# A change to a kernel

A Trainium2 kernel in raw Bass. Each change is traced through the code before it is run; then its result is given, and at the end why.

## The inputs

From the reference program:

~~~python
kernel_name = 'mk_conv_preact_d2_conv_nhwc768_r2_d5494c'
~~~

The reference program's inputs, by name, type and shape:

~~~text
x: float32 [32, 14, 14, 384]
L0_conv_Wx: float32 [1152, 384]
L0_conv_bx: float32 [1152]
L0_conv_Wh: float32 [1152, 384]
L0_conv_bh: float32 [1152]
L0_conv_Wp: float32 [384, 384]
L1_conv_in_proj_w: float32 [384, 384]
L1_conv_conv_w: float32 [192, 1, 3, 3]
L1_conv_conv_b: float32 [192]
L1_conv_x_proj_w: float32 [4, 56, 192]
L1_conv_dt_projs_w: float32 [4, 192, 24]
L1_conv_dt_projs_b: float32 [4, 192]
L1_conv_A_logs: float32 [768, 16]
L1_conv_Ds: float32 [768]
L1_conv_out_norm_g: float32 [192]
L1_conv_out_norm_b: float32 [192]
L1_conv_out_proj_w: float32 [384, 192]
~~~

## The kernel

This version passes the check below. Parts that the changes do not touch are left out, as marked.

~~~python
from contextlib import ExitStack
import concourse.bass as bass
from concourse import mybir
F32 = mybir.dt.float32
BF16 = mybir.dt.bfloat16
ALU = mybir.AluOpType
ACT = mybir.ActivationFunctionType
B, H, W, C = 32, 14, 14, 384
T = H * W
KC = C // 128
R_BANK, Z_BANK, N_BANK = 0, 2, 4
NJ = 4
CJ = C // NJ
SEQ = KC * B
G3 = 3 * CJ
GN = 12
PAIRS = B // 2
DI = C // 2
N = 16
R = 24
K4 = 4
T2 = 2 * T
TC = 3 * T
GRP = 12
GC = 4 * T
RING = 6
HALF_C = GC // 2
DEC = 3
KS = (0, 2, 1, 3)
CHUNK = 16 * T
EPS = 1e-5
UNROLL = 32
A_LOG_MAX = 88.72
SMALL = 0.022
P_CW, P_CB, P_DTB, P_AL, P_DS, P_G, P_B = 0, 9, 10, 14, 78, 82, 83
NP = 84
def build(nc, x_seq, x_pair, wx, wh, bx, bh, wp, win, par, xproj, dtproj, wout, out):
    x1_dram = nc.dram_tensor("x1_dram", [PAIRS, 128, KC * T2], F32)
    z_dram = nc.dram_tensor("z_dram", [PAIRS, 128, TC], F32)
    xc_dram = nc.dram_tensor("xc_dram", [PAIRS, 128, TC], F32)
    b_by_state = nc.dram_tensor("b_by_state", [K4, N, 2, T], F32)
    b_by_image = nc.dram_tensor("b_by_image", [K4, 2, N, T], F32)
    with ExitStack() as ctx:
        def sb(name, shape, dt=F32):
            return ctx.enter_context(nc.sbuf_tensor(name, shape, dt))
        def sem(name):
            return ctx.enter_context(nc.semaphore(name))
# ... lines 48 to 52 left out
        par01 = sb("par01", [128, NP])
        par2 = sb("par2", [128, NP])
# ... lines 55 to 104 left out
        ps = ctx.enter_context(nc.psum_tensor("ps", [128, 8, 512], F32))
        seq = arena[:, :].rearrange("p (c t) -> p c t", t=T)
        used = [0]
        def carve(cols):
            a = arena[:, used[0]:used[0] + cols]
            used[0] += cols
            return a
# ... lines 112 to 126 left out
        poly = carve(TC)
        z_fin = carve(TC)
        y_hw = carve(TC)
        y_wh = carve(TC)
        yc = carve(TC)
        ysq = carve(TC)
        rs = carve(TC)
        o_sb = xhat[:, :, :]
        assert used[0] <= T * SEQ
        s = {n: sem(n) for n in (
# ... lines 137 to 139 left out
            "st_done", "a_gn", "a_g1", "a_g2", "a_std", "a_rstd",
            "xs_tmp", "x_ready", "xpart_done", "h_ready", "r_pre_ready", "n_pre_ready", "z_pre_ready", "blocks_ready", "r_ready", "z_gate_ready", "rh_ready", "pre_ready", "tanh_ready", "mix_step",
            "hnat_ready", "hist_done",
            "xin_ready", "yproj_ready", "x1_ready", "x1_spilled", "stats_ready", "gn_step", "g1_ready",
            "g2_ready", "rstd_ready", "xhat_ready", "inproj_whole", "inproj_ready", "pad_ready", "z_ready",
            "conv01_step", "conv2_step", "xc_ready", "z_spilled", "xc_spilled",
            "xc_loaded", "xt_ready", "bc_ready", "xdbl_ready", "resid_ready", "mid_ready", "parts_ready",
            "dt_ready", "dt_read", "soft_step", "series_step", "choice_ready", "log_ready", "delta_ready", "du_ready",
            "b_ready", "c_ready", "decay_ready", "drive_ready", "scan_done", "readout_ready", "reduced",
            "y_drained", "centred", "yc_ready", "ysq_ready", "var_ready", "rstd2_step", "norm_step", "gated",
            "oproj_ready", "o_ready", "out_stored", "fin_z", "fin_x1",
            "b_spilled", "b_chunk0", "b_chunk1", "b_chunk2", "skipped")}
        convs = ((pad01, conv01_out, 2 * H + 1, par01, s["conv01_step"]), (pad2, conv2_out, H, par2, s["conv2_step"]))
        def conv_taps(eng, i, taps):
            for tap in taps:
                for pad, conv, rows, table, step in convs:
                    win_ = pad[:, tap // 3:tap // 3 + rows, tap % 3:tap % 3 + W]
                    dst = conv[:, 0:rows, :]
                    wv = table[:, P_CW + tap:P_CW + tap + 1]
                    if tap == 0:
                        ins = eng.tensor_scalar(dst, win_, wv, table[:, P_CB:P_CB + 1], ALU.mult, ALU.add)
                    else:
                        eng.wait_ge(step, i * 9 + tap)
                        ins = eng.scalar_tensor_tensor(dst, win_, wv, dst, ALU.mult, ALU.add)
                    ins.then_inc(step, 1)
        def two_images(rows):
            return rows.rearrange("p (b r) w -> p b r w", b=2)[:, :, 0:H, :]
        def group_aps(g):
            if g < 8:
                return (lambda a: a[:, 0:T2].unsqueeze(1).broadcast_to([128, 2, T2]),
                        lambda bank: ps[:, bank:bank + 2, 0:T2],
                        lambda a: a.rearrange("p (m c) -> p m c", m=2))
            return (lambda a: a[:, T2:TC].unsqueeze(1).unsqueeze(1).broadcast_to([128, 2, 2, T]),
                    lambda bank: ps[:, bank:bank + 2, 0:T2].rearrange("p m (q t) -> p m q t", q=2),
                    lambda a: a.rearrange("p (m q t) -> p m q t", m=2, q=2))
        def half_cols(hf):
            return slice(hf * HALF_C, (hf + 1) * HALF_C)
        block = ctx.enter_context(nc.Block())
        PARAM_LOADS, LATE_LOADS = 6 + 2 * NJ, 8
        NQ = 4
        QUARTER = SEQ // NQ
        @block.sync
        def _(sp):
# ... lines 183 to 207 left out
            def load_x(i):
                sp.wait_ge(s["xin_ready"], i * 16)
                sp.dma_start(flat(x_in), dram(x_pair, i)).then_inc(s["xin_ready"], 16)
            def spill_z(i):
                sp.wait_ge(s["z_ready"], i * 2 + 2)
                sp.dma_start(dram(z_dram, i), z_out[:, :]).then_inc(s["z_spilled"], 16)
            def spill_xc(i):
                sp.wait_ge(s["xc_ready"], i * 2 + 2)
                sp.dma_start(dram(xc_dram, i), xc_out[:, :]).then_inc(s["xc_spilled"], 16)
            def spill_a(i):
                sp.wait_ge(s["x1_ready"], i + 1)
                sp.wait_ge(s["x1_spilled"], i * 16)
                sp.dma_start(dram(x1_dram, i), flat(x1)).then_inc(s["x1_spilled"], 16)
# ... lines 221 to 235 left out
            def spill_b(P, k):
                sp.wait_ge(s["xdbl_ready"], P * 2 + 2)
                for img in range(2):
                    sp.dma_start(b_by_state[k][:, img, :], xdbl[N * img:N * img + N, 0:T]).then_inc(s["b_spilled"], 16)
                sp.dma_start(b_by_image[k].rearrange("i n t -> (i n) t"), xdbl[0:2 * N, 0:T]).then_inc(s["b_spilled"], 16)
# ... lines 241 to 260 left out
            def fin_loads(i):
                sp.dma_start(z_fin, dram(z_dram, i)).then_inc(s["fin_z"], 16)
                sp.dma_start(flat(x1), dram(x1_dram, i)).then_inc(s["fin_x1"], 16)
            def next_x(i):
                sp.wait_ge(s["skipped"], i + 1)
                sp.dma_start(xc, dram(xc_dram, i + 1)).then_inc(s["xc_loaded"], 16)
            def store(i):
                sp.wait_ge(s["o_ready"], i * 3 + 3)
                sp.dma_start(dram(out, i), o_sb.rearrange("p a b -> p (a b)")).then_inc(s["out_stored"], 16)
            def pair(i, head, last):
                for st in range(K4):
                    ahead = not (last and st == K4 - 1)
                    P1, k1 = i * 4 + (st + 1), KS[(st + 1) % K4]
                    if ahead:
                        spill_b(P1, k1)
                        spread_b(P1, k1, 0)
                    if st == 1 and not last:
                        next_x(i)
                    if ahead:
                        spread_b(P1, k1, 1)
                    if st == 3 and not head:
                        store(i - 1)
                    if ahead:
                        spread_b(P1, k1, 2)
                    if st == 3:
                        if not head:
                            sp.wait_ge(s["out_stored"], i * 16)
                        fin_loads(i)
# ... lines 289 to 295 left out
        def _(pool):
# ... lines 297 to 325 left out
            def norm(t, p, first=False):
                if not first:
                    pool.wait_ge(s["x_ready"], t)
                pool.tensor_tensor(x_tmp[:, :], tok(t), gmean[:, :], ALU.subtract).then_inc(s["xs_tmp"], 1)
                pool.wait_ge(s["xs_tmp"], t + 1)
                if not first:
                    pool.wait_ge(s["xpart_done"], t - 1)
                pool.tensor_tensor(x_cur[:, p, :], x_tmp[:, :], grstd[:, :], ALU.mult).then_inc(s["x_ready"], 1)
            def tok(t):
                return seq[:, :, bass.ds(t, 1)].rearrange("p c o -> p (c o)") if not isinstance(t, int) else seq[:, :, t]
            def keep(t, p):
                pool.wait_ge(s["h_ready"], t + 2)
                pool.tensor_copy(tok(t), h_t[:, p, :]).then_inc(s["hist_done"], 1)
# ... lines 339 to 348 left out
            def rstd_c(i):
                pool.wait_ge(s["gn_step"], i * 8 + 7)
                pool.tensor_tensor(grstd[:, 0:6], gsum[:, 0:6], neg_half[:, 0:6], ALU.pow
                    ).then_inc(s["rstd_ready"], 1)
# ... lines 353 to 356 left out
            def resid_of(P, st):
                pool.wait_ge(s["xdbl_ready"], P * 2 + 2)
                pool.tensor_tensor(resid[0:96, :], xdbl[0:96, T:T2], bcs[st][0:96, :], ALU.subtract
                    ).then_inc(s["resid_ready"], 1)
            def low_parts(P, st):
                pool.wait_ge(s["mid_ready"], P * 2 + 2)
                pool.tensor_tensor(bcs[st][64:96, :], resid[64:96, :], midt[64:96, :], ALU.subtract
                    ).then_inc(s["parts_ready"], 1)
                pool.wait_ge(s["parts_ready"], P + 1)
            def delta_step(n, P, k, b, early=False):
                if n == 0:
                    pool.wait_ge(s["soft_step"], P * 4 + 3)
                    pool.tensor_tensor(poly, poly, soft, ALU.mult).then_inc(s["series_step"], 1)
                elif n == 1:
                    pool.wait_ge(s["soft_step"], P * 4 + 4)
                    pool.wait_ge(s["series_step"], P * 2 + 1)
                    pool.tensor_tensor(poly, poly, lnp, ALU.subtract).then_inc(s["series_step"], 1)
                elif n == 2:
                    pool.wait_ge(s["series_step"], P * 2 + 2)
                    pool.tensor_tensor(lnp, lnp, relu, ALU.add).then_inc(s["log_ready"], 1)
                elif n == 3:
                    pool.wait_ge(s["choice_ready"], P + 1)
                    pool.wait_ge(s["log_ready"], P + 1)
                    if not early:
                        pool.wait_ge(s["decay_ready"], (P - 1) * (2 * GRP))
                    pool.tensor_tensor(delta[b], lnp, poly, ALU.add).then_inc(s["delta_ready"], 1)
                else:
                    pool.wait_ge(s["delta_ready"], P + 1)
                    if not early:
                        pool.wait_ge(s["drive_ready"], (P - 1) * GRP)
                    pool.tensor_tensor(du[b], delta[b], xt if k % 2 else xc, ALU.mult).then_inc(s["du_ready"], 1)
            def drive(P, st, g, G, early):
                dux, _, view = group_aps(g)
                b = st % 2
                if g == 0:
                    pool.wait_ge(s["du_ready"], P + 1)
                if g % 4 == 0:
                    pool.wait_ge(s[f"b_chunk{g // 4}"], P * 16 + 16 if g < 8 else P * 32 + 32)
                if not early:
                    pool.wait_ge(s["reduced"], G - (RING - 1))
                src = b_chunk[g // 4][:, g % 4 * GC:(g % 4 + 1) * GC]
                pool.tensor_tensor(view(hb[(st * GRP + g) % RING]), dux(du[b]), view(src), ALU.mult
                    ).then_inc(s["drive_ready"], 1)
            pool.wait_ge(s["xc_loaded"], 16)
            resid_of(0, 0)
            low_parts(0, 0)
            for n in range(5):
                delta_step(n, 0, 0, 0, True)
            def pair(i, head, last):
                for st in range(K4):
                    P = i * 4 + st
                    P1, n1, k1 = i * 4 + (st + 1), (st + 1) % K4, KS[(st + 1) % K4]
                    ahead = not (last and st == K4 - 1)
                    for g in range(GRP):
                        drive(P, st, g, i * (K4 * GRP) + (st * GRP + g), head and st * GRP + g < RING)
                        if not ahead:
                            continue
                        if g == 0:
                            resid_of(P1, n1)
                        if g == 3:
                            pool.wait_ge(s["drive_ready"], i * (K4 * GRP) + (st * GRP + g + 1))
                            low_parts(P1, n1)
                        if 6 <= g < 11:
                            delta_step(g - 6, P1, k1, n1 % 2, head and st == 0)
            pair(0, True, False)
            with nc.Fori(1, PAIRS - 1, engines=[pool.engine], hint_back_edge=True) as i:
                pair(i, False, False)
            pair(PAIRS - 1, False, True)
        @block.vector
        def _(dve):
            dve.memset(series_bias[:, :], -(3.0 ** 0.5) / 4.0).then_inc(s["const_ready"], 1)
            dve.memset(h_nat[:, :], 0.0).then_inc(s["const_ready"], 1)
            dve.memset(h_t[:, 1, :], 0.0).then_inc(s["h_ready"], 1)
            dve.memset(blocks[:, :], 0.0).then_inc(s["blocks_ready"], 1)
            dve.wait_ge(s["blocks_ready"], 1)
            for j in range(NJ):
                dve.memset(blocks[32 * j:32 * j + 32, 32 * j:32 * j + 32], 1.0).then_inc(s["blocks_ready"], 1)
            dve.memset(bc_w[:, :, :, :, :], 0.0).then_inc(s["bcw_step"], 1)
# ... lines 435 to 495 left out
            dve.wait_ge(s["a_gn"], 5)
            dve.tensor_reduce(gsum[:, :], dev[:, :, :], mybir.AxisListType.X, ALU.add).then_inc(s["a_gn"], 1)
            dve.wait_ge(s["setup_step"], 10)
            dve.wait_ge(s["ident_ready"], 1)
# ... lines 500 to 567 left out
            def deviations(i):
# ... lines 569 to 578 left out
                dve.wait_ge(s["gn_step"], i * 8 + 5)
                dve.tensor_tensor(gsum[:, 0:6], dv[:, :, 0], dv[:, :, 1], ALU.add).then_inc(s["gn_step"], 1)
            def variance(i):
                dve.wait_ge(s["g2_ready"], i + 1)
                dve.tensor_scalar(gsum[:, 0:6], ps[:, 7, 0:6], 1.0 / T, EPS, ALU.mult, ALU.add
                    ).then_inc(s["gn_step"], 1)
            def shift(i):
                dve.wait_ge(s["rstd_ready"], i + 1)
                dve.scalar_tensor_tensor(gmean[:, 0:6], gmean[:, 0:6], -1.0, grstd[:, 0:6], ALU.mult, ALU.mult
                                         ).then_inc(s["gn_step"], 1)
            def convolve(i, taps, first=False):
                if taps[0] == 0:
                    dve.wait_ge(s["pad_ready"], i * 2 + 2)
                    if not first:
                        dve.wait_ge(s["xc_ready"], i * 2)
                conv_taps(dve, i, taps)
# ... lines 595 to 599 left out
            def norm_and_convolve(i, first=False):
                add_and_stats(i)
                if not first:
                    convolve(i - 2, range(4, 6))
                deviations(i)
                if not first:
                    convolve(i - 2, range(6, 9))
                variance(i)
                convolve(i - 1, range(0, 2), first)
                shift(i)
                convolve(i - 1, range(2, 4))
# ... lines 611 to 617 left out
            def scan(st, g, hf, G):
# ... lines 619 to 624 left out
                if KS[st] < 2:
                    dve.tensor_tensor_scan(h, ps[:, bank, 0:HALF_C], h, 0.0, ALU.mult, ALU.add
                        ).then_inc(s["scan_done"], 1)
                else:
                    dve.tensor_tensor_scan(h[:, ::-1], ps[:, bank, 1:HALF_C + 1][:, ::-1], h[:, ::-1], 0.0, ALU.mult, ALU.add
                                           ).then_inc(s["scan_done"], 1)
            def read_out(st, g, G):
                _, bank, view = group_aps(g)
                h = view(hb[(st * GRP + g) % RING])
                dve.wait_ge(s["scan_done"], G * 2 + 2)
                dve.wait_ge(s["c_ready"], G + 1)
                dve.tensor_tensor(h, h, bank(3), ALU.mult).then_inc(s["readout_ready"], 1)
            def gate(i):
                dve.wait_ge(s["rstd2_step"], i * 3 + 3)
                dve.wait_ge(s["fin_z"], i * 16 + 16)
                for lo, hi, table in ((0, T2, par01), (T2, TC, par2)):
                    dve.scalar_tensor_tensor(yc[:, lo:hi], yc[:, lo:hi], table[:, P_G:P_G + 1], rs[:, lo:hi],
                                             ALU.mult, ALU.mult).then_inc(s["norm_step"], 1)
                dve.wait_ge(s["norm_step"], i * 2 + 2)
                for lo, hi, table in ((0, T2, par01), (T2, TC, par2)):
                    dve.scalar_tensor_tensor(yc[:, lo:hi], yc[:, lo:hi], table[:, P_B:P_B + 1], z_fin[:, lo:hi],
                                             ALU.add, ALU.mult).then_inc(s["gated"], 1)
            def choose(P):
                dve.wait_ge(s["series_step"], P * 2 + 2)
                dve.scalar_tensor_tensor(poly, soft, SMALL, poly, ALU.is_lt, ALU.mult
                    ).then_inc(s["choice_ready"], 1)
            def pair(i, head, last):
                for st in range(K4):
                    for g in range(GRP):
                        G = i * (K4 * GRP) + (st * GRP + g)
                        for hf in range(2):
                            scan(st, g, hf, G)
                        read_out(st, g, G)
                        if g == 8 and not (last and st == K4 - 1):
                            choose(i * K4 + (st + 1))
                        if (st, g) == (1, 11) and not head:
                            gate(i - 1)
            choose(0)
            pair(0, True, False)
            with nc.Fori(1, PAIRS - 1, engines=[dve.engine], hint_back_edge=True) as i:
                pair(i, False, False)
            pair(PAIRS - 1, False, True)
            gate(PAIRS - 1)
        @block.scalar
        def _(act):
            act.wait_ge(s["params_in"], 16 * PARAM_LOADS)
            act.wait_ge(s["bcw_step"], 1)
            stage = x1[:, :, :].rearrange("p a b -> p (a b)")
            n56 = K4 * (R + 2 * N)
            for rows, tile, img, col in ((slice(0, 128), 0, 0, 0), (slice(0, 128), 1, 1, 0),
                                         (slice(0, 64), 2, 0, n56), (slice(64, 128), 2, 1, n56)):
                src = stage[rows, col:col + n56].rearrange("p (k m) -> p k m", k=K4)
# ... lines 677 to 689 left out
            def step(t, p):
                act.wait_ge(s["r_pre_ready"], t + 1)
                act.activation(r_gate[:, :], ps[:, R_BANK + p, 0:CJ], ACT.Sigmoid).then_inc(s["r_ready"], 1)
                act.wait_ge(s["z_pre_ready"], t + 1)
                act.activation(z_gate[:, :], ps[:, Z_BANK + p, 0:CJ], ACT.Sigmoid).then_inc(s["z_gate_ready"], 1)
                act.wait_ge(s["pre_ready"], t + 1)
                act.activation(cand[:, :], cand_pre[:, :], ACT.Tanh).then_inc(s["tanh_ready"], 1)
# ... lines 697 to 714 left out
            def conv_silu(i, first=False):
                if not first:
                    act.wait_ge(s["xc_spilled"], i * 16)
                act.wait_ge(s["conv2_step"], i * 9 + 9)
                act.activation(xc_out[:, T2:TC], conv2_out[:, :, :].rearrange("p h w -> p (h w)"), ACT.Silu
                    ).then_inc(s["xc_ready"], 1)
                act.wait_ge(s["conv01_step"], i * 9 + 9)
                act.activation(xc_out[:, 0:T2].rearrange("p (b h w) -> p b h w", b=2, h=H), two_images(conv01_out[:, :, :]), ACT.Silu
                    ).then_inc(s["xc_ready"], 1)
            def normalise(i, first=False):
                act.wait_ge(s["gn_step"], i * 8 + 8)
                if not first:
                    act.wait_ge(s["inproj_ready"], i)
                for c in range(6):
                    v = (slice(None), c // 2, slice(c % 2 * T, c % 2 * T + T))
                    act.activation(xhat[v], x1[v], ACT.Identity, scale=grstd[:, c:c + 1], bias=gmean[:, c:c + 1]
                                   ).then_inc(s["xhat_ready"], 1)
# ... lines 732 to 745 left out
            def turn(i):
                act.wait_ge(s["xc_loaded"], i * 16 + 16)
                act.activation(xt.rearrange("p (r w h) -> p r h w", r=3, w=W),
                               xc.rearrange("p (r h w) -> p r h w", r=3, h=H), ACT.Copy
                                   ).then_inc(s["xt_ready"], 1)
            def read_bc(P, st, first=False):
                act.wait_ge(s["bc_ready"], P * 2 + 2)
                if not first:
                    act.wait_ge(s["dt_ready"], P * 2)
                    act.wait_ge(s["resid_ready"], P)
                    act.wait_ge(s["b_spilled"], P * 48)
                act.activation(xdbl[:, :], ps[:, 7, 0:T2], ACT.Copy).then_inc(s["xdbl_ready"], 1)
                act.activation(bcs[st][0:96, :], ps[0:96, 7, T:T2], ACT.Copy).then_inc(s["xdbl_ready"], 1)
            def mid_parts(P, st):
                act.wait_ge(s["resid_ready"], P + 1)
                act.activation(bcs[st][32:64, :], resid[32:64, :], ACT.Copy).then_inc(s["mid_ready"], 1)
                act.activation(midt[64:96, :], resid[64:96, :], ACT.Copy).then_inc(s["mid_ready"], 1)
            def softplus(P, k, part, first=False):
                act.wait_ge(s["dt_ready"], P * 2 + (part + 1))
                if not first and part == 0:
                    act.wait_ge(s["delta_ready"], P)
                lo, hi, table = ((0, T2, par01), (T2, TC, par2))[part]
                bias = table[:, P_DTB + k:P_DTB + k + 1]
                act.activation(soft[:, lo:hi], ps[:, 7, 0:hi - lo], ACT.Abs, bias=bias).then_inc(s["dt_read"], 1)
                act.activation(relu[:, lo:hi], ps[:, 7, 0:hi - lo], ACT.Relu, bias=bias).then_inc(s["dt_read"], 1)
            def series(P, part):
                if part == 0:
                    act.wait_ge(s["dt_read"], P * 4 + 4)
                    act.activation(soft, soft, ACT.Exp, scale=-1.0).then_inc(s["soft_step"], 1)
                    act.wait_ge(s["soft_step"], P * 4 + 1)
                    act.activation(poly, soft, ACT.Square, scale=3.0 ** -0.5, bias=series_bias[:, 0:1]
                        ).then_inc(s["soft_step"], 1)
                else:
                    act.wait_ge(s["soft_step"], P * 4 + 2)
                    act.activation(poly, poly, ACT.Copy, bias=13.0 / 16.0).then_inc(s["soft_step"], 1)
                    act.activation(lnp, soft, ACT.Ln, bias=1.0).then_inc(s["soft_step"], 1)
            def decays(P, st, g, hf, H, early=False):
                k, b = KS[st], st % 2
# ... lines 784 to 790 left out
                if g < 8:
                    src = delta[b][:, 0:T2].rearrange("p (r t) -> p r t", r=2)[:, :, lo:lo + T - 1]
                    c = k * N + 2 * g + hf
                    ins = act.activation(r, src, ACT.Exp, scale=a01[:, c:c + 1], bias=abias01[:, c:c + 1])
                else:
                    for m in range(2):
                        c = k * N + 4 * (g - 8) + 2 * hf + m
                        ins = act.activation(r[:, m, :], delta[b][:, T2 + lo:T2 + lo + T - 1], ACT.Exp,
                                             scale=a2[:, c:c + 1], bias=abias2[:, c:c + 1])
                ins.then_inc(s["decay_ready"], 1)
            def drain(i, end):
                act.wait_ge(s["reduced"], i * (K4 * GRP) + (48 if end else 24))
                for dst, bank, rows in (((y_wh if end else y_hw)[:, 0:T2], 5, 2), ((y_wh if end else y_hw)[:, T2:TC], 6, 1)):
                    src = ps[:, bank, 0:rows * T]
                    if end:
                        dst = dst.rearrange("p (r h w) -> p r h w", h=H, w=W)
                        src = src.rearrange("p (r w h) -> p r h w", w=W, h=H)
                    act.activation(dst, src, ACT.Copy).then_inc(s["y_drained"], 1)
            def centred(i, part):
                act.wait_ge(s["centred"], i * 2 + (part + 1))
                lo, hi = ((0, T2), (T2, TC))[part]
                act.activation(yc[:, lo:hi], ps[:, 7, 0:hi - lo], ACT.Copy).then_inc(s["yc_ready"], 1)
            def square(i):
                act.wait_ge(s["yc_ready"], i * 2 + 2)
                act.activation(ysq, yc, ACT.Square).then_inc(s["ysq_ready"], 1)
            def result(i, oc):
                act.wait_ge(s["oproj_ready"], i * 3 + (oc + 1))
                act.activation(o_sb[:, oc, :], ps[:, 7, 0:T2], ACT.Copy).then_inc(s["o_ready"], 1)
            def log_var(i, part):
                act.wait_ge(s["var_ready"], i * 2 + (part + 1))
                lo, hi = ((0, T2), (T2, TC))[part]
                act.activation(rs[:, lo:hi], ps[:, 7, 0:hi - lo], ACT.Ln, bias=EPS).then_inc(s["rstd2_step"], 1)
            def rstd(i):
                act.wait_ge(s["rstd2_step"], i * 3 + 2)
                act.activation(rs, rs, ACT.Exp, scale=-0.5).then_inc(s["rstd2_step"], 1)
            def pair(i, head, last):
                for st in range(K4):
                    P1, n1, k1 = i * 4 + (st + 1), (st + 1) % K4, KS[(st + 1) % K4]
                    ahead = not (last and st == K4 - 1)
                    for g in range(GRP):
                        for hf in range(2):
                            H = i * (2 * K4 * GRP) + (2 * (st * GRP + g) + hf)
                            decays(i * 4 + st, st, g, hf, H, head and 2 * (st * GRP + g) + hf < DEC)
                        if g == 1:
                            if st == 0 and not head:
                                drain(i - 1, True)
                            if st == 2:
                                drain(i, False)
                        if ahead:
                            if g == 2:
                                softplus(P1, k1, 0)
                            if g == 3:
                                mid_parts(P1, n1)
                            if g == 4:
                                softplus(P1, k1, 1)
                            if g == 5:
                                series(P1, 0)
                            if g == 6:
                                series(P1, 1)
                        if not head:
                            if (st, g) in ((0, 6), (0, 8)):
                                centred(i - 1, g // 2 - 3)
                            if (st, g) == (0, 9):
                                square(i - 1)
                            if (st, g) in ((1, 6), (1, 8)):
                                log_var(i - 1, g // 2 - 3)
                            if (st, g) == (1, 9):
                                rstd(i - 1)
                            if (st, g) in ((2, 6), (2, 8)):
                                result(i - 1, g // 2 - 3)
                            if (st, g) == (3, 6):
                                result(i - 1, 2)
                        if (st, g) == (3, 7) and not last:
                            act.wait_ge(s["du_ready"], i * 4 + 4)
                            turn(i + 1)
                        if g == 11 and not (last and st >= 2):
                            read_bc(i * 4 + (st + 2), (st + 2) % K4)
            turn(0)
            read_bc(0, 0, True)
            mid_parts(0, 0)
            softplus(0, 0, 0, True)
# ... lines 872 to 881 left out
                pair(i, False, False)
            pair(PAIRS - 1, False, True)
            drain(PAIRS - 1, True)
            for part in range(2):
                centred(PAIRS - 1, part)
            square(PAIRS - 1)
            for part in range(2):
                log_var(PAIRS - 1, part)
            rstd(PAIRS - 1)
            for oc in range(KC):
                result(PAIRS - 1, oc)
        @block.tensor
        def _(pe):
            def group_average(src, bank, cols, done):
                for oc in range(KC):
                    ks = [k for k in range(KC) if abs(k - oc) < 2]
                    for k in ks:
                        mm = pe.matmul(ps[:, bank, oc * cols:(oc + 1) * cols], gavg[:, k, oc * 128:(oc + 1) * 128],
                                       src[:, k * cols:(k + 1) * cols], start=(k == ks[0]), stop=(k == ks[-1]))
                mm.then_inc(done, 1)
# ... lines 902 to 906 left out
            def x_part(p):
                for bank, at, cols in ((R_BANK, 0, CJ), (Z_BANK, CJ, CJ), (N_BANK, 2 * CJ, 2 * CJ)):
                    pe.matmul(ps[:, bank + p, 0:cols], blocks[:, :], bias_parts[:, at:at + cols], start=True, stop=False)
                for bank, lo in ((R_BANK, CJ), (N_BANK, 0), (Z_BANK, 2 * CJ)):
                    for k in range(KC):
                        for j in range(NJ):
                            mm = pe.matmul(ps[32 * j:32 * j + 32, bank + p, 0:CJ], x_cur[:, p, 32 * k:32 * k + 32],
                                           wx_sb[:, k, j, lo:lo + CJ], start=False, stop=False)
                mm.then_inc(s["xpart_done"], 1)
            def h_part(p):
                for bank, at, lo, done in ((R_BANK, 0, 0, "r_pre_ready"), (N_BANK, CJ, CJ, "n_pre_ready"), (Z_BANK, 0, 2 * CJ, "z_pre_ready")):
                    for k in range(KC):
                        for j in range(NJ):
                            mm = pe.matmul(ps[32 * j:32 * j + 32, bank + p, at:at + CJ], h_t[:, 1 - p, 32 * k:32 * k + 32],
                                           wh_sb[:, k, j, lo:lo + CJ], start=False, stop=(k == KC - 1))
                    mm.then_inc(s[done], 1)
# ... lines 923 to 928 left out
            def step(t, p, last=False):
                pe.wait_ge(s["h_ready"], t + 1)
                h_part(p)
                if not last:
                    pe.wait_ge(s["x_ready"], t + 2)
                    x_part(1 - p)
# ... lines 935 to 939 left out
            def y_proj(i, first=False):
                if not first:
                    pe.wait_ge(s["x1_ready"], i)
                for oc in range(KC):
                    for k in range(KC):
                        col = i * 2 + k * 32
                        rhs = seq[:, col:col + 2, :] if isinstance(i, int) else seq[:, bass.ds(col, 2), :]
                        mm = pe.matmul(ps[:, oc, 0:T2].rearrange("p (b t) -> p b t", b=2), wp_sb[:, k, oc * 128:(oc + 1) * 128],
                                       rhs, start=(k == 0), stop=(k == KC - 1))
                mm.then_inc(s["yproj_ready"], 1)
            def in_proj_whole(i, first=False):
                pe.wait_ge(s["xhat_ready"], i * 6 + 6)
                if not first:
                    pe.wait_ge(s["z_ready"], i * 2)
                    pe.wait_ge(s["pad_ready"], i * 2)
                for bank, lo in ((3, 0), (5, DI)):
                    for k in range(KC):
                        mm = pe.matmul(ps[:, bank, 0:T2], win_sb[:, k, lo:lo + 128], xhat[:, k, :], start=(k == 0), stop=(k == KC - 1))
                mm.then_inc(s["inproj_whole"], 1)
            def in_proj_halves(i):
                for col, lo in ((0, 128), (T, DI + 128)):
                    for k in range(KC):
                        for b in range(2):
                            mm = pe.matmul(ps[64 * b:64 * b + 64, 4, col:col + T], win_sb[:, k, lo:lo + 64],
                                           xhat[:, k, b * T:(b + 1) * T], start=(k == 0), stop=(k == KC - 1))
                mm.then_inc(s["inproj_ready"], 1)
            def mean_sums(i):
                pe.wait_ge(s["gn_step"], i * 8 + 1)
                group_average(gsum, 6, 2, s["g1_ready"])
            def var_sums(i):
                pe.wait_ge(s["gn_step"], i * 8 + 6)
                group_average(gsum, 7, 2, s["g2_ready"])
            pe.wait_ge(s["hist_done"], T)
            def project(i, first=False):
                y_proj(i)
                in_proj_whole(i - 1, first)
                mean_sums(i)
                in_proj_halves(i - 1)
                var_sums(i)
# ... lines 979 to 987 left out
            def bc_proj(i, k, bc):
                x = xt if k % 2 else xc
                if bc == 0:
                    pe.wait_ge(s["xc_loaded"], i * 16 + 16)
                    if k % 2:
                        pe.wait_ge(s["xt_ready"], i + 1)
                for tile in range(3):
                    mm = pe.matmul(ps[:, 7, bc * T:(bc + 1) * T], bc_w[:, k, bc, tile, :], x[:, tile * T:(tile + 1) * T],
                                   start=(tile == 0), stop=(tile == 2))
                mm.then_inc(s["bc_ready"], 1)
            def dt_proj(P, k, part):
                if part == 0:
                    pe.wait_ge(s["xdbl_ready"], P * 2 + 2)
                    pe.matmul(ps[:, 7, 0:T2], dt_w[:, k, 0, :], xdbl[:, :], start=True, stop=True
                        ).then_inc(s["dt_ready"], 1)
                else:
                    pe.wait_ge(s["dt_read"], P * 4 + 2)
                    pe.matmul(ps[:, 7, 0:T], dt_w[:, k, 1, :], xdbl[:, 0:T], start=True, stop=False)
                    pe.matmul(ps[:, 7, 0:T], dt_w[:, k, 2, :], xdbl[:, T:T2], start=False, stop=True
                        ).then_inc(s["dt_ready"], 1)
            def spread(g, b):
                rhs = bcs[b][0:96, :]
                for m in range(4):
                    n, kind = (2 * g + m // 2, m % 2) if g < 8 else (4 * (g - 8) + m, 2)
                    mm = pe.matmul(ps[:, 3 + m // 2, m % 2 * T:m % 2 * T + T], sel[:, n, kind, :], rhs, start=True, stop=True)
                mm.then_inc(s["c_ready"], 1)
            def reduce(st, g):
                h = hb[(st * GRP + g) % RING]
                runs = 2 if g < 8 else 4
                cols = GC // runs
                opens, closes = st % 2 == 0 and g in (0, 8), st % 2 == 1 and g in (7, 11)
                for m in range(runs):
                    mm = pe.matmul(ps[:, 5 if g < 8 else 6, 0:cols], ident[:, :], h[:, m * cols:(m + 1) * cols],
                                   start=(opens and m == 0), stop=(closes and m == runs - 1))
                mm.then_inc(s["reduced"], 1)
            def skip():
                pe.matmul(ps[:, 5, 0:T2], skip01[:, :], xc[:, 0:T2], start=False, stop=False)
                pe.matmul(ps[:, 6, 0:T], skip2[:, :], xc[:, T2:TC], start=False, stop=False).then_inc(s["skipped"], 1)
            def over_channels(weights, parts, part, done, opens=True, closes=True):
                mm = None
                for src in parts:
                    first, last = opens and src is parts[0], closes and src is parts[-1]
                    if part == 0:
                        pe.matmul(ps[:, 7, 0:T2], weights[:, 0, :], src[:, 0:T2], start=first, stop=False)
                        pe.matmul(ps[:, 7, 0:T], weights[:, 1, :], src[:, T2:TC], start=False, stop=False)
                        mm = pe.matmul(ps[:, 7, T:T2], weights[:, 2, :], src[:, T2:TC], start=False, stop=last)
                    else:
                        pe.matmul(ps[:, 7, 0:T], weights[:, 3, :], src[:, T2:TC], start=first, stop=False)
                        pe.matmul(ps[:, 7, 0:T], weights[:, 4, :], src[:, 0:T], start=False, stop=False)
                        mm = pe.matmul(ps[:, 7, 0:T], weights[:, 5, :], src[:, T:T2], start=False, stop=last)
                if closes:
                    mm.then_inc(done, 1)
            def centre_hw(i):
                pe.wait_ge(s["y_drained"], i * 4 + 4)
                over_channels(centring, (y_hw,), 0, s["centred"], closes=False)
            def centre_wh():
                over_channels(centring, (y_wh,), 0, s["centred"], opens=False)
            def centre_rest(i):
                pe.wait_ge(s["yc_ready"], i * 2 + 1)
                over_channels(centring, (y_hw, y_wh), 1, s["centred"])
            def var(i, part):
                if part == 0:
                    pe.wait_ge(s["ysq_ready"], i + 1)
                else:
                    pe.wait_ge(s["rstd2_step"], i * 3 + 1)
                over_channels(avg, (ysq,), part, s["var_ready"])
            def out_proj(i, oc):
                pe.wait_ge(s["gated"], i * 2 + 2)
                if oc:
                    pe.wait_ge(s["o_ready"], i * 3 + oc)
                c = slice(oc * 128, (oc + 1) * 128)
                pe.matmul(ps[:, 7, 0:T2], wout01[:, c], yc[:, 0:T2], start=True, stop=False)
                for b in range(2):
                    pe.matmul(ps[:, 7, b * T:(b + 1) * T], wout2[:, b, c], yc[:, T2:TC], start=False, stop=False)
            def residual(i, oc):
                if oc == 0:
                    pe.wait_ge(s["fin_x1"], i * 16 + 16)
                pe.matmul(ps[:, 7, 0:T2], ident[:, :], x1[:, oc, :], start=False, stop=True
                    ).then_inc(s["oproj_ready"], 1)
            def pair(i, head, last):
                for st in range(K4):
                    P = i * K4 + st
                    P1, k1 = i * K4 + (st + 1), KS[(st + 1) % K4]
                    ahead = not (last and st == K4 - 1)
                    for g in range(GRP):
                        G = i * (K4 * GRP) + (st * GRP + g)
                        opening = head and (st, g) == (0, 0)
                        if g == 0:
                            pe.wait_ge(s["parts_ready"], P + 1)
                        if not opening:
                            pe.wait_ge(s["readout_ready"], G)
                        spread(g, st)
                        if not opening:
                            if (st, g) == (0, 1) and not head:
                                pe.wait_ge(s["y_drained"], i * 4)
                            if (st, g) == (2, 1):
                                pe.wait_ge(s["y_drained"], i * 4 + 2)
                            reduce(*((st, g - 1) if g else ((st - 1) % K4, GRP - 1)))
                        if ahead and g == 0:
                            dt_proj(P1, k1, 0)
                        if ahead and g == 2:
                            dt_proj(P1, k1, 1)
                        if not head:
                            if g in (3, 4) and ahead:
                                if st != 3 or g == 3:
                                    pe.wait_ge(s["dt_read"], P1 * 4 + 4)
                            if (st, g) == (0, 3):
                                centre_hw(i - 1)
                            if (st, g) == (0, 4):
                                centre_wh()
                            if (st, g) == (0, 6):
                                centre_rest(i - 1)
                            if (st, g) in ((1, 4), (1, 6)):
                                var(i - 1, g // 2 - 2)
                            if (st, g) in ((2, 3), (2, 6), (3, 3)):
                                out_proj(i - 1, (0 if g == 3 else 1) if st == 2 else 2)
                            if (st, g) in ((2, 4), (2, 6), (3, 4)):
                                residual(i - 1, (0 if g == 4 else 1) if st == 2 else 2)
                        if g in (8, 9) and not (last and st >= 2):
                            if g == 8:
                                pe.wait_ge(s["dt_read"], P1 * 4 + 4)
                                if not head:
                                    if st == 0:
                                        pe.wait_ge(s["yc_ready"], (i - 1) * 2 + 2)
                                    if st == 1:
                                        pe.wait_ge(s["rstd2_step"], (i - 1) * 3 + 2)
                                    if st == 2:
                                        pe.wait_ge(s["o_ready"], (i - 1) * 3 + 2)
                                    if st == 3:
                                        pe.wait_ge(s["o_ready"], (i - 1) * 3 + 3)
                            bc_proj(i if st < 2 else i + 1, KS[(st + 2) % K4], g - 8)
                        if (st, g) == (0, 10):
                            skip()
            pe.wait_ge(s["bcw_step"], 13)
            pe.wait_ge(s["sel_step"], 13)
            pe.wait_ge(s["ident_ready"], 1)
            pe.wait_ge(s["gn_step"], 8 * PAIRS)
# ... lines 1125 to 1144 left out
            centre_rest(PAIRS - 1)
            pe.wait_ge(s["yc_ready"], 2 * PAIRS)
            for part in range(2):
                var(PAIRS - 1, part)
            for oc in range(KC):
                if oc == 0:
                    pe.wait_ge(s["rstd2_step"], 3 * PAIRS)
                out_proj(PAIRS - 1, oc)
                residual(PAIRS - 1, oc)
def dram(t, i):
    return t[i] if isinstance(i, int) else t[bass.ds(i, 1), :, :].rearrange("o p c -> (o p) c")
def flat(t):
    return t[:, :, :].rearrange("p a b -> p (a b)")
def kernel(**inputs):
# ... lines 1159 to 1183 left out
    for name, v in lay.items():
        v = np.ascontiguousarray(v)
        arrays[name] = v
        args.append(nc.dram_tensor(name, v.shape, mybir.dt.from_np(v.dtype), kind="ExternalInput").ap())
    args.append(nc.dram_tensor("out_0", (PAIRS, 128, KC * T2), F32, kind="ExternalOutput").ap())
# ... lines 1189 to 1193 left out
~~~

## The check

Each version is built for the chip and then run in the instruction-level simulator with its race detector on. The run must end, and the outputs must be finite and agree with the reference within bounds. A version can fail by a data race, a semaphore race, a deadlock, NaN or inf, wrong values, a read of memory that it has not written, or a refusal by the build. The simulator fills memory that was never written with NaN and refuses most reads of bytes that still belong to an earlier tile.

## Change 1, to the kernel above

~~~diff
--- before.py
+++ after.py
@@ -146,7 +146,7 @@
             "xc_loaded", "xt_ready", "bc_ready", "xdbl_ready", "resid_ready", "mid_ready", "parts_ready",
             "dt_ready", "dt_read", "soft_step", "series_step", "choice_ready", "log_ready", "delta_ready", "du_ready",
             "b_ready", "c_ready", "decay_ready", "drive_ready", "scan_done", "readout_ready", "reduced",
-            "y_drained", "centred", "yc_ready", "ysq_ready", "var_ready", "rstd2_step", "norm_step", "gated",
+            "y_drained", "centred", "yc_ready", "ysq_ready", "var_ready", "rstd2_step", "norm_step", "affine_done", "gated",
             "oproj_ready", "o_ready", "out_stored", "fin_z", "fin_x1",
             "b_spilled", "b_chunk0", "b_chunk1", "b_chunk2", "skipped")}
         convs = ((pad01, conv01_out, 2 * H + 1, par01, s["conv01_step"]), (pad2, conv2_out, H, par2, s["conv2_step"]))
@@ -397,6 +397,13 @@
                 src = b_chunk[g // 4][:, g % 4 * GC:(g % 4 + 1) * GC]
                 pool.tensor_tensor(view(hb[(st * GRP + g) % RING]), dux(du[b]), view(src), ALU.mult
                     ).then_inc(s["drive_ready"], 1)
+            def normed(i):
+                pool.wait_ge(s["rstd2_step"], i * 3 + 3)
+                pool.tensor_tensor(ysq, yc, rs, ALU.mult).then_inc(s["norm_step"], 1)
+            def gated(i):
+                pool.wait_ge(s["affine_done"], i * 2 + 2)
+                pool.wait_ge(s["fin_z"], i * 16 + 16)
+                pool.tensor_tensor(yc, ysq, z_fin, ALU.mult).then_inc(s["gated"], 1)
             pool.wait_ge(s["xc_loaded"], 16)
             resid_of(0, 0)
             low_parts(0, 0)
@@ -409,19 +416,26 @@
                     ahead = not (last and st == K4 - 1)
                     for g in range(GRP):
                         drive(P, st, g, i * (K4 * GRP) + (st * GRP + g), head and st * GRP + g < RING)
+                        if (st, g) == (2, 4) and not head:
+                            normed(i - 1)
+                        if (st, g) == (2, 7) and not head:
+                            gated(i - 1)
                         if not ahead:
                             continue
-                        if g == 0:
+                        if g == 4:
                             resid_of(P1, n1)
-                        if g == 3:
+                        if g == 8:
                             pool.wait_ge(s["drive_ready"], i * (K4 * GRP) + (st * GRP + g + 1))
                             low_parts(P1, n1)
-                        if 6 <= g < 11:
-                            delta_step(g - 6, P1, k1, n1 % 2, head and st == 0)
+                        if g >= 10:
+                            for n in (0, 1, 2) if g == 10 else (3, 4):
+                                delta_step(n, P1, k1, n1 % 2, head and st == 0)
             pair(0, True, False)
             with nc.Fori(1, PAIRS - 1, engines=[pool.engine], hint_back_edge=True) as i:
                 pair(i, False, False)
             pair(PAIRS - 1, False, True)
+            normed(PAIRS - 1)
+            gated(PAIRS - 1)
         @block.vector
         def _(dve):
             dve.memset(series_bias[:, :], -(3.0 ** 0.5) / 4.0).then_inc(s["const_ready"], 1)
@@ -634,16 +648,6 @@
                 dve.wait_ge(s["scan_done"], G * 2 + 2)
                 dve.wait_ge(s["c_ready"], G + 1)
                 dve.tensor_tensor(h, h, bank(3), ALU.mult).then_inc(s["readout_ready"], 1)
-            def gate(i):
-                dve.wait_ge(s["rstd2_step"], i * 3 + 3)
-                dve.wait_ge(s["fin_z"], i * 16 + 16)
-                for lo, hi, table in ((0, T2, par01), (T2, TC, par2)):
-                    dve.scalar_tensor_tensor(yc[:, lo:hi], yc[:, lo:hi], table[:, P_G:P_G + 1], rs[:, lo:hi],
-                                             ALU.mult, ALU.mult).then_inc(s["norm_step"], 1)
-                dve.wait_ge(s["norm_step"], i * 2 + 2)
-                for lo, hi, table in ((0, T2, par01), (T2, TC, par2)):
-                    dve.scalar_tensor_tensor(yc[:, lo:hi], yc[:, lo:hi], table[:, P_B:P_B + 1], z_fin[:, lo:hi],
-                                             ALU.add, ALU.mult).then_inc(s["gated"], 1)
             def choose(P):
                 dve.wait_ge(s["series_step"], P * 2 + 2)
                 dve.scalar_tensor_tensor(poly, soft, SMALL, poly, ALU.is_lt, ALU.mult
@@ -657,14 +661,11 @@
                         read_out(st, g, G)
                         if g == 8 and not (last and st == K4 - 1):
                             choose(i * K4 + (st + 1))
-                        if (st, g) == (1, 11) and not head:
-                            gate(i - 1)
             choose(0)
             pair(0, True, False)
             with nc.Fori(1, PAIRS - 1, engines=[dve.engine], hint_back_edge=True) as i:
                 pair(i, False, False)
             pair(PAIRS - 1, False, True)
-            gate(PAIRS - 1)
         @block.scalar
         def _(act):
             act.wait_ge(s["params_in"], 16 * PARAM_LOADS)
@@ -813,6 +814,11 @@
             def square(i):
                 act.wait_ge(s["yc_ready"], i * 2 + 2)
                 act.activation(ysq, yc, ACT.Square).then_inc(s["ysq_ready"], 1)
+            def affine(i):
+                act.wait_ge(s["norm_step"], i + 1)
+                for lo, hi, table in ((0, T2, par01), (T2, TC, par2)):
+                    act.activation(ysq[:, lo:hi], ysq[:, lo:hi], ACT.Identity, scale=table[:, P_G:P_G + 1], bias=table[:, P_B:P_B + 1]
+                                   ).then_inc(s["affine_done"], 1)
             def result(i, oc):
                 act.wait_ge(s["oproj_ready"], i * 3 + (oc + 1))
                 act.activation(o_sb[:, oc, :], ps[:, 7, 0:T2], ACT.Copy).then_inc(s["o_ready"], 1)
@@ -856,10 +862,10 @@
                                 log_var(i - 1, g // 2 - 3)
                             if (st, g) == (1, 9):
                                 rstd(i - 1)
-                            if (st, g) in ((2, 6), (2, 8)):
-                                result(i - 1, g // 2 - 3)
-                            if (st, g) == (3, 6):
-                                result(i - 1, 2)
+                            if (st, g) == (2, 2):
+                                affine(i - 1)
+                            if (st, g) in ((2, 8), (3, 5), (3, 7)):
+                                result(i - 1, {8: 0, 5: 1, 7: 2}[g])
                         if (st, g) == (3, 7) and not last:
                             act.wait_ge(s["du_ready"], i * 4 + 4)
                             turn(i + 1)
@@ -888,6 +894,7 @@
             for part in range(2):
                 log_var(PAIRS - 1, part)
             rstd(PAIRS - 1)
+            affine(PAIRS - 1)
             for oc in range(KC):
                 result(PAIRS - 1, oc)
         @block.tensor
@@ -1052,7 +1059,7 @@
                     pe.wait_ge(s["rstd2_step"], i * 3 + 1)
                 over_channels(avg, (ysq,), part, s["var_ready"])
             def out_proj(i, oc):
-                pe.wait_ge(s["gated"], i * 2 + 2)
+                pe.wait_ge(s["gated"], i + 1)
                 if oc:
                     pe.wait_ge(s["o_ready"], i * 3 + oc)
                 c = slice(oc * 128, (oc + 1) * 128)
@@ -1099,10 +1106,9 @@
                                 centre_rest(i - 1)
                             if (st, g) in ((1, 4), (1, 6)):
                                 var(i - 1, g // 2 - 2)
-                            if (st, g) in ((2, 3), (2, 6), (3, 3)):
-                                out_proj(i - 1, (0 if g == 3 else 1) if st == 2 else 2)
-                            if (st, g) in ((2, 4), (2, 6), (3, 4)):
-                                residual(i - 1, (0 if g == 4 else 1) if st == 2 else 2)
+                            if (st, g) in ((2, 6), (3, 3), (3, 5)):
+                                out_proj(i - 1, {6: 0, 3: 1, 5: 2}[g])
+                                residual(i - 1, {6: 0, 3: 1, 5: 2}[g])
                         if g in (8, 9) and not (last and st >= 2):
                             if g == 8:
                                 pe.wait_ge(s["dt_read"], P1 * 4 + 4)
@@ -1112,7 +1118,7 @@
                                     if st == 1:
                                         pe.wait_ge(s["rstd2_step"], (i - 1) * 3 + 2)
                                     if st == 2:
-                                        pe.wait_ge(s["o_ready"], (i - 1) * 3 + 2)
+                                        pe.wait_ge(s["o_ready"], (i - 1) * 3 + 1)
                                     if st == 3:
                                         pe.wait_ge(s["o_ready"], (i - 1) * 3 + 3)
                             bc_proj(i if st < 2 else i + 1, KS[(st + 2) % K4], g - 8)
~~~

### Trace

1. Hunks in order.
 - Names: one new semaphore, `affine_done`.
 - Pool: new `normed(i)` (reads yc and rs, writes ysq, incs norm_step) and `gated(i)` (reads ysq and z_fin, writes yc, incs gated).
 - Pool `pair`: normed at (2,4), gated at (2,7), both before `continue`. resid_of moves from g=0 to 4, low_parts from 3 to 8, and the delta steps from 6..10 to 10 (0,1,2) and 11 (3,4). Tail calls are added.
 - DVE: `gate` and its two calls go.
 - ACT: `affine(i)` on ysq at (2,2) and in the tail. Results move to (2,8), (3,5), (3,7).
 - PE: out_proj waits gated `i + 1`. out_proj+residual move to (2,6), (3,3), (3,5). The wait before bc_proj at st 2 becomes `(i - 1) * 3 + 1`.

2. Arithmetic and operands. Old: (yc·G·rs + B)·z. New: ysq = yc·rs, then Identity with scale P_G and bias P_B, then ·z_fin, over the same par01/par2 column split. The value is the same. Pool touches SBUF only, which matters because the Trainium skill (PSUM page) says GpSimd cannot reach PSUM. Identity with [128,1] scale and bias already occurs in `normalise`. All four tiles are TC columns wide, so shapes match.

3. Counts. normed now incs norm_step once per pair: for pair 0, affine(0) waits 1; for pair 7, 8; for pair 15, 16. affine incs twice, and gated waits `i * 2 + 2`: 2, 16, 32. gated incs once, and out_proj waits 1, 8, 16. No printed line but the removed gate used norm_step. These match.

4. Lifetime of ysq. Could normed overwrite ysq while PE still reads it in var? normed waits `rstd2_step` i*3+3; rstd follows both log_vars, each of which waits var_ready from the last matmul of its part. Closed. Does affine run in place safely? It waits norm_step, and its two instructions touch disjoint columns. The next square(i) writes ysq after gated read it: gated → PE out_proj → later PE centre matmuls → centred → yc_ready → square. Closed.

5. Lifetime of yc. gated writes yc after normed read it, via norm_step, affine, affine_done. The next centred(i) write follows PE centring matmuls issued after out_proj at (3,5), and PE matmuls complete in program order per the Trainium skill's TensorE page. z_fin is reloaded by fin_loads(i) after `out_stored` i*16; the store waited for o_ready, which rests on gated. RAW on z_fin: gated waits fin_z i*16+16.

6. Removed waits. gate's waits on rstd2_step and fin_z reappear in normed and gated. Later DVE instructions (scan, read_out, choose) carry their own.

7. Bank 7, stage 2. dt_proj part 0 at (2,0), part 1 at (2,2), then the dt_read P1*4+4 wait at g=3, so out_proj 0 at (2,6) follows both softplus reads. result 0 at ACT (2,8) incs o_ready to (i-1)*3+1, exactly what PE (2,8) awaits before bc_proj overwrites. The weakened count is right, since only one result is outstanding.

8. Bank 7, stage 3. dt_proj at (3,0) waits xdbl_ready, after read_bc at ACT (2,11). PE (3,3) waits dt_read +4, then out_proj 1 waits o_ready +1. out_proj 2 at (3,5) waits +2, the result at ACT (3,5). bc_proj at (3,8) waits +3, the result at ACT (3,7). In the last pair stage 3 has no dt_proj and stage 2 no bc_proj, so the o_ready waits suffice.

9. Deadlock, ACT against Pool. ACT (2,2) stops in affine until Pool (2,4). Pool's drive there (G=12P+4) needs reduced ≥ 12P−1, groups to (1,10), reduced by PE at (1,11). rstd2_step is from ACT (1,9). No return path. ACT g=3 mid_parts waits resid_of at Pool g=4; the same count holds.

10. Deadlock, PE against Pool. PE (2,6) waits gated from Pool (2,7), whose drive needs reductions through (2,1); PE finished reduce (2,5) before stopping. affine_done came at ACT (2,2). Pool g=5 and 6 ask for less.

11. Deadlock, DVE against Pool. choose at g=8 waits series_step, now from Pool g=10. drive at g=10 needs reductions through group 4, and DVE has read out 0..8. soft_step +3 and +4 come from ACT g=6. low_parts at g=8 needs mid_ready from ACT g=3. At g=11, step 3 waits choice_ready, which DVE gives once series_step arrives; drive 11 needs only group 5. Closed.

12. Deadlock, PE against ACT. ACT (3,5) result 1 needs PE (3,3); PE (3,5) issues spread and reduce 4 before waiting on it. The exact ring waits inside decays and scan are left out; DEC=3 would ask for scans up to about (3,4), whose readouts need spreads already issued.

13. Later moves. Step 4 of stage 1's delta now reads xc at (0,11), while `next_x` reloads xc in SP's stage 1. `skipped` from PE (0,10) does not cover it. Before next_x, SP does spread_b for stage 2 chunk 0, which overwrites b_chunk[0], read by the drives of stage 1, g=0..3. Its wait is left out; reuse of that single chunk calls for drive_ready 16 in pair 0, and drive(1,0) waits du_ready 2. The printed lines show no hole. turn(i+1) at (3,7) waits du_ready i*4+4, met at (2,11).

14. resid, midt, xdbl. read_bc at g=11 waits resid_ready, already given at g=4. low_parts ends with a parts_ready wait on Pool, so the next resid_of cannot overtake it, and the next mid_parts waits on that resid_of. PE's parts_ready at the next g=0 follows from Pool g=8.

15. delta and du buffers. Steps 3 and 4 keep waits decay_ready (P1−1)*24 and drive_ready (P1−1)*12, releasing the buffers used two stages earlier. softplus waits delta_ready before rewriting soft. Closed.

16. Tail. ACT rstd, Pool normed, ACT affine, Pool gated, PE out_proj 0: a straight chain. fin_z for pair 15 is loaded in SP's stage 3. o_sb reuse follows out_stored through fin_x1 and residual 0.

17. Weighing. No fault found. The riskiest access is the later du read of xc, resting on the chunk-reuse wait and `pool.wait_ge(s["du_ready"], P + 1)`; next is bank 7 at (2,8), closed by the `(i - 1) * 3 + 1` wait. The version is expected to pass.

Verdict before the run: it passes the check (chance of passing: 85 in 100).

### Result

The version passed the check. It also gave the right result on a Trainium2 chip.

## Why change 1 passed

A near version failed with a data race:

~~~text
RaceCondition: Serialization hazard (Pool instruction with Q7 core 4 reading SBUF partitions 64-79 then Pool instruction with Q7 core 0 reading SBUF partitions 64-79): the earlier instruction is Pool instruction #764 and engine Pool is only synchronized with Pool instructions through #763 when the current instruction issues; two Q7 cores both reading, or both writing, the same 16 SBUF partitions at the same time can corrupt data and hang the Pool engine (seen on trn2 hardware). Make the Pool engine wait for the earlier instruction's completion before it issues the current one.
Earlier instruction:
[cut]
~~~

From that version to this one:

~~~diff
--- before.py
+++ after.py
@@ -419,5 +419,5 @@
                         if (st, g) == (2, 4) and not head:
                             normed(i - 1)
-                        if (st, g) == (2, 8) and not head:
+                        if (st, g) == (2, 7) and not head:
                             gated(i - 1)
                         if not ahead:
~~~

The tight spot is the entry to `low_parts`. It works on `resid[64:96, :]` and `midt[64:96, :]`, so Q7 cores are counted from partition 64 and core 0 reads 64-79. A full-height Pool instruction such as `gated` starts at partition 0, so its core 4 reads those same partitions. The message states the rule: Pool must wait for the earlier instruction's completion before issuing the second.

The guard is `pool.wait_ge(s["drive_ready"], i * (K4 * GRP) + (st * GRP + g + 1))`, which at (2,8) waits for drive (2,8). With `if (st, g) == (2, 7) and not head:` the order is drive 7, `gated`, drive 8, wait, `low_parts`. The GPSIMD page says a core starts its share of the next instruction after finishing its share of the last. Completion of drive 8 on all cores therefore covers `gated`.

The near version placed `gated` at (2,8), after drive 8. The wait still reached only that drive. Likely #763 is the drive, #764 is `gated`, and the unnamed reader is `low_parts`. That matches "only synchronized with Pool instructions through #763". The exit is held by `pool.wait_ge(s["parts_ready"], P + 1)`.

The trace in hindsight. The forecast was right, but the trace did not see the risk that decides this case. Step 14 looked at `low_parts` only from its exit ("ends with a parts_ready wait on Pool") and never asked which Pool instruction precedes its entry, or how cores map at start partition 64. Step 17 accordingly named the xc read as riskiest.

The deadlock steps 9 to 11 and the bank 7 counts in steps 7 and 8 recount correctly. Step 13 rested on the left-out wait in `spread_b`, and step 12 on the ring wait in `decays`. The pass shows no race or hang there in the simulated run; the chip run shows only that its result was right.

To carry over. When Pool work is inserted or moved near a Pool instruction whose operands start at another partition, check that the wait before that instruction covers the last full-height Pool instruction ahead of it, not just the one the wait was written for.
